# A change to a kernel

A Trainium2 kernel in Tile for eight cores. Each change is traced through the code before it is run; then its result is given, and at the end why.

## The inputs

From the reference program:

~~~python
kernel_name = 'mk_perceiver_d1_seqx_r2_db2112'
~~~

The reference program's inputs, by name, type and shape, before any split over the cores:

~~~text
x: bfloat16 [8, 128, 512]
ctx_1024: bfloat16 [8, 2048, 512]
L0_xattn_Wq: bfloat16 [512, 16, 64]
L0_xattn_bq: bfloat16 [16, 64]
L0_xattn_Wk: bfloat16 [512, 16, 64]
L0_xattn_bk: bfloat16 [16, 64]
L0_xattn_Wv: bfloat16 [512, 16, 64]
L0_xattn_bv: bfloat16 [16, 64]
L0_xattn_Wo: bfloat16 [16, 64, 512]
L0_xattn_bo: bfloat16 [512]
L0_attn_Wq: bfloat16 [512, 512]
L0_attn_bq: bfloat16 [512]
L0_attn_Wk: bfloat16 [512, 512]
L0_attn_bk: bfloat16 [512]
L0_attn_Wv: bfloat16 [512, 512]
L0_attn_bv: bfloat16 [512]
L0_attn_Wo: bfloat16 [512, 512]
L0_attn_bo: bfloat16 [512]
L0_ffn_wg: bfloat16 [512, 8]
L0_ffn_W1: bfloat16 [8, 512, 2048]
L0_ffn_b1: bfloat16 [8, 2048]
L0_ffn_W2: bfloat16 [8, 2048, 512]
L0_ffn_b2: bfloat16 [8, 512]
~~~

## The kernel

This version passes the check below. Parts that the changes do not touch are left out, as marked.

~~~python
import numpy as np
import concourse.bass as bass
from concourse import mybir
BF = mybir.dt.bfloat16
F32 = mybir.dt.float32
AF = mybir.ActivationFunctionType
ALU = mybir.AluOpType
AX = mybir.AxisListType
CORES = ("core_a", "core_b", "hbm")
P = 128
D = 512
S = 2048
F = 2048
E = 8
CAP = 161
CW = 81
CT = ((0, 81), (81, 80))
N_SINK = 20
def input_shard_spec():
    return {
        "x": (CORES, None, None),
        "ctx_1024": (CORES, None, None),
        "L0_ffn_W1": (CORES, None, None),
        "L0_ffn_b1": (CORES, None),
        "L0_ffn_W2": (CORES, None, None),
        "L0_ffn_b2": (CORES, None),
    }
def kernel(tc, ins, outs):
# ... lines 29 to 33 left out
        np.repeat(np.arange(8, dtype=np.float32)[:, None], P, axis=1), name="pid_table"
# ... lines 35 to 39 left out
    ):
        ident = cst.tile([P, P], BF, name="ident")
        nc.gpsimd.memset(ident[:], 1.0)
        nc.gpsimd.affine_select(ident[:], ident[:], [[-1, P]], ALU.is_equal, 0.0, base=0, channel_multiplier=1)
        ones = cst.tile([P, P], BF, name="ones")
        nc.vector.memset(ones[:], 1.0)
        warm = cst.tile([P, 512], BF, name="warm")
        nc.gpsimd.memset(warm[:], 1.0)
        tri = cst.tile([P, P], BF, name="tri")
        nc.gpsimd.affine_select(tri[:], ones[:], [[1, P]], ALU.is_ge, 0.0, base=0, channel_multiplier=-1)
        neghalf = cst.tile([P, 1], F32, name="neghalf")
        nc.vector.memset(neghalf[:], -0.5)
        selp = cst.tile([P, 4, P], BF, name="selp")
        nrm = cst.tile([P, 2, P], BF, name="nrm")
        iota8 = cst.tile([P, 8], BF, name="iota8")
        iotac = cst.tile([P, CAP], BF, name="iotac")
        cidx = cst.tile([P, 16], F32, name="cidx")
        identf = cst.tile([P, P], F32, name="identf")
        def late_constants():
            nc.gpsimd.memset(selp[:], 1.0)
            nc.gpsimd.affine_select(selp[:], selp[:], [[-1, 4], [0, P]], ALU.is_equal, 0.0, base=0, channel_multiplier=1)
            nc.gpsimd.memset(nrm[:], 0.0)
            nc.gpsimd.iota(iota8[:], [[1, 8]], base=0, channel_multiplier=0, allow_small_or_imprecise_dtypes=True)
            nc.gpsimd.iota(iotac[:], [[1, CAP]], base=1, channel_multiplier=0, allow_small_or_imprecise_dtypes=True)
            nc.gpsimd.iota(cidx[:], [[CAP, 8], [CW, 2]], base=1, channel_multiplier=1, allow_small_or_imprecise_dtypes=True)
            nc.gpsimd.tensor_copy(identf[:], ident[:])
        bg_pool = tc.sbuf_pool(name="big", bufs=1)
        with bg_pool as bg:
            ctxT = [bg.tile([P, 4, 512], BF, name="ctxT%d" % c) for c in range(4)]
            wk = bg.tile([P, 4, 1024], BF, name="wk")
            wv = bg.tile([P, 4, 1024], BF, name="wv")
            wq = bg.tile([P, 4, 1024], BF, name="wq")
            xt = cst.tile([P, D], BF, name="xt")
            rows = cst.tile([40, P], BF, name="rows")
            brow = cst.tile([1, 5, D], BF, name="brow")
            pidc = cst.tile([P, 1], F32, name="pidc")
            def cload(c, r0_, r1):
                nc.sync.dma_start_transpose(ctxT[c][:, :, r0_:r1], ctx_d[0, c * 512 + r0_:c * 512 + r1, :])
            def wload(eng, t, nm, c0, c1):
                eng.dma_start(t[:, :, c0:c1],
                              ins[nm].rearrange("(c p) h k -> p c (h k)", p=P)[:, :, c0:c1])
            rowk = cst.tile([8, P], BF, name="rowk")
# ... lines 82 to 89 left out
            r0 = 0
# ... lines 91 to 96 left out
            NB = r0
# ... lines 98 to 102 left out
            wo = wts.tile([P, 8, D], BF, name="wo")
            nc.sync.dma_start(wo[:], ins["L0_xattn_Wo"][:, :, :].rearrange("(b two) k d -> (two k) b d", two=2))
            for i, nm in enumerate(("L0_xattn_bo", "L0_attn_bv", "L0_attn_bo", "L0_attn_bq", "L0_attn_bk")):
                nc.sync.dma_start(brow[:, i, :], ins[nm][:].rearrange("(a d) -> a d", a=1))
            aw = {}
            for nm in ("Wq", "Wk", "Wv", "Wo"):
                aw[nm] = wts.tile([P, 4, D], BF, name="aw" + nm)
                nc.sync.dma_start(aw[nm][:], ins["L0_attn_" + nm].rearrange("(c p) d -> p c d", p=P))
            wg = wts.tile([P, 4, E], BF, name="wg")
            nc.sync.dma_start(wg[:], ins["L0_ffn_wg"].rearrange("(c p) e -> p c e", p=P))
            wact = cst.tile([P, 1], F32, name="wact")
# ... lines 114 to 117 left out
            x1 = sm.tile([P, D], F32, name="x1")
            xn2 = sm.tile([P, D], BF, name="xn2")
            V = bg.tile([P, 16, 16, 65], BF, name="V")
            nc.gpsimd.memset(V[:, :, :, 64:65], 1.0)
            qT = bg.tile([P, 8, P], BF, name="qT")
            sums = sm.tile([P, 16], F32, name="sums")
            def ln_stats(xin, nm):
                st = sm.tile([P, 6], F32, name="st" + nm)
                mv = sm.tile([P, 2], F32, name="mv" + nm)
                rs = sm.tile([P, 2], F32, name="rs" + nm)
                nc.vector.bn_stats(st[:], xin)
                nc.vector.bn_aggr(mv[:], st[:])
                nc.vector.tensor_scalar(rs[:, 0:1], mv[:, 1:2], 1e-5, None, ALU.add)
                nc.gpsimd.tensor_tensor(rs[:, 1:2], rs[:, 0:1], neghalf[:], ALU.pow)
                return mv, rs
            def ln_apply(xin, xn_out, mv, rs):
                for h0 in (0, D // 2):
                    nc.vector.tensor_scalar(xn_out[:, h0:h0 + D // 2], xin[:, h0:h0 + D // 2], mv[:, 0:1], rs[:, 1:2],
                                            ALU.subtract, ALU.mult)
            def layernorm(xin, xn_out, nm):
                mv, rs = ln_stats(xin, nm)
                ln_apply(xin, xn_out, mv, rs)
                return rs
# ... lines 141 to 144 left out
            ):
                bcol = cst.tile([P, 64], F32, name="bcol")
                bcolk = cst.tile([P, 8], F32, name="bcolk")
                bo4 = cst.tile([P, 4, P], BF, name="bo4")
                wg2 = cst.tile([P, 4, 2 * E], BF, name="wg2")
                wog2 = cst.tile([P, 4, 2 * E], BF, name="wog2")
                def bias(nm, j):
                    o = bias_at[nm] + j
                    return bcol[:, o:o + 1]
                xn = bg.tile([P, D], BF, name="xn")
                xnT = bg.tile([P, 4, P], BF, name="xnT")
                KT, PT, AO, AT = {}, {}, {}, {}
                def kproj_mm(hp, sc, parts=((0, 512),)):
                    kps = ps.tile([P, 512], F32, tag="mm", name="kps")
                    for a0, a1 in parts:
                        for k in range(4):
                            nc.tensor.matmul(kps[:, a0:a1], wk[:, k, hp * P:(hp + 1) * P], ctxT[sc][:, k, a0:a1],
                                             start=(k == 0), stop=(k == 3))
                    return kps
                def kproj_out(hp, sc, kps):
                    if sc == 0:
                        KT[hp] = kp.tile([P, S], BF, name="kt")
                    nc.vector.tensor_scalar(KT[hp][:, sc * 512:(sc + 1) * 512], kps[:], bcolk[:, hp:hp + 1], None, ALU.add)
                def kproj(hp, sc):
                    kproj_out(hp, sc, kproj_mm(hp, sc))
                def vproj(hp, sc, eng="v"):
                    pv_ = ps.tile([P, 4, P], F32, tag="mm", name="pv")
# ... lines 172 to 182 left out
                def qproj(g, tag):
                    qp = ps.tile([P, 4, P], F32, tag=tag, name="qp", bufs=1)
                    for i in range(4):
                        hp = g * 4 + i
                        for k in range(4):
                            nc.tensor.matmul(qp[:, i, :], wq[:, k, hp * P:(hp + 1) * P], xnT[:, k, :],
                                             start=(k == 0), stop=(k == 3))
                    o = bias_at["bq"] + g * 4
                    nc.vector.tensor_tensor(qT[:, g * 4:(g + 1) * 4, :], qp[:],
                                            bcol[:, o:o + 4].rearrange("p (b a) -> p b a", a=1).to_broadcast([P, 4, P]),
                                            ALU.add)
                def scores(hp, sgs):
                    if sgs[0] == 0:
                        PT[hp] = pp.tile([P, 2, 16, P], BF, name="pt")
                    for sg in sgs:
                        sp = ps.tile([P, 2, 512], F32, tag="st", name="sp")
# ... lines 199 to 206 left out
                def pv(hp, by_group=False):
                    op = ps.tile([P, 2, 65], F32, tag="o", name="op", bufs=1)
# ... lines 209 to 217 left out
                    rec = sm.tile([P, 2], F32, name="rec", bufs=2)
                    nc.vector.reciprocal(rec[:], op[:, :, 64])
                    AO[hp] = sm.tile([P, 2, 64], BF, name="ao", bufs=2)
                    nc.vector.tensor_tensor(AO[hp][:], op[:, :, 0:64],
                                            rec[:].rearrange("p (h a) -> p h a", a=1).to_broadcast([P, 2, 64]), ALU.mult)
                def attn_t(hp):
                    tp = ps.tile([P, P], BF, tag="o", name="tpa", bufs=1)
                    nc.tensor.transpose(tp[:], AO[hp][:].rearrange("p h d -> p (h d)"), ident[:])
                    AT[hp] = sm.tile([P, P], BF, name="at", bufs=2)
                    nc.vector.tensor_scalar(AT[hp][:], tp[:], bias("bv", hp), None, ALU.add)
                def wo_acc(xo, hp):
                    nc.tensor.matmul(xo[:], AT[hp][:], wo[:, hp, :], start=False, stop=(hp == 7))
                def xo_begin():
                    xo = ps.tile([P, D], F32, tag="xo", name="xo", bufs=1)
                    nc.tensor.matmul(xo[:], ones[0:1, :], brow[:, 0, :], start=True, stop=False)
                    nc.tensor.matmul(xo[:], ident[:], xt[:], start=False, stop=False)
                    return xo
                layernorm(xt, xn, "a")
                with tc.manual_schedule(engines={mybir.EngineType.PE}):
                    wu = ps.tile([P, 512], F32, tag="xo", name="wu", bufs=1)
                    for i in range(34):
                        nc.tensor.matmul(wu[:, 0:P], ones[:], ones[:], start=True, stop=True)
                    bps = ps.tile([P, 64], BF, tag="o", name="bps", bufs=1)
# ... lines 241 to 244 left out
                    for c in range(4):
# ... lines 246 to 252 left out
                        if c == 1:
                            tp = ps.tile([P, 4, P], BF, tag="o", name="tpx", bufs=1)
# ... lines 255 to 257 left out
                            bps = ps.tile([P, 64], BF, tag="o", name="bps", bufs=1)
# ... lines 259 to 265 left out
                    for hp in range(8):
# ... lines 267 to 282 left out
                        if hp == 3:
                            gm = ps.tile([P, E], F32, tag="o", name="gm", bufs=1)
                            for k in range(4):
                                nc.tensor.matmul(gm[:], ones[:], wg[:, k, :], start=(k == 0), stop=(k == 3))
                            gms = sm.tile([P, E], F32, name="gms")
                            nc.scalar.mul(gms[:], gm[:], 1.0 / D)
                            wgc = sm.tile([P, 4, E], F32, name="wgc")
# ... lines 290 to 301 left out
                    ok = sm.tile([P, 16], F32, name="ok")
                    ok2 = sm.tile([P, 16], F32, name="ok2")
                    cnt = sm.tile([P, 1], F32, name="cnt")
                    cntb = sm.tile([P, 1], BF, name="cntb")
# ... lines 306 to 308 left out
                    awoT = sm.tile([P, 4, 4, P], BF, name="awoT")
                    def wo_t(j):
                        tp = ps.tile([P, 4, P], BF, tag="mm", name="tpw")
                        for c in range(4):
                            nc.tensor.transpose(tp[:, c, :], aw["Wo"][:, c, j * P:(j + 1) * P], ident[:])
                        nc.scalar.copy(awoT[:, j], tp[:])
                    def spin(n, w=P):
                        wu = ps.tile([P, 2, 512], F32, tag="st", name="wu")
                        for i in range(n):
                            nc.tensor.matmul(wu[:, 0, 0:w], ones[:], warm[:, 0:w], start=True, stop=True)
# ... lines 319 to 322 left out
                    cps = ps.tile([1, 1], F32, tag="o", name="cps", bufs=1)
# ... lines 324 to 326 left out
                    cint = sm.tile([1, 1], mybir.dt.int32, name="cint")
# ... lines 328 to 332 left out
                    spin(10)
                    wogp = ps.tile([P, 4, 2 * E], F32, tag="mm", name="wogp")
# ... lines 335 to 337 left out
                    wogs = sm.tile([P, 4, 2 * E], F32, name="wogs")
                    nc.scalar.copy(wogs[:], wogp[:])
                good = nc.values_load(cint[:], min_val=0, max_val=2048)
                with tc.If(good != 2048, preferred_fallthrough_block=False):
                    x1b = xo_begin()
                    qz = [sm.tile([P, P], BF, name="qz%d" % h) for h in range(2)]
                    for h in range(2):
                        nc.vector.memset(qz[h][:], 0.0)
                    with tc.For_i(0, 8, 1) as hp:
                        kt = kp.tile([P, S], BF, name="kt")
                        for sc in range(4):
                            kps = ps.tile([P, 512], F32, tag="mm", name="kps")
# ... lines 350 to 354 left out
                        op = ps.tile([P, 2, 65], F32, tag="o", name="op", bufs=1)
                        for h in range(2):
# ... lines 357 to 359 left out
                            mxs = sm.tile([P, 2], F32, name="mxs", bufs=2)
                            for half in range(2):
                                sp = ps.tile([P, 2, 512], F32, tag="st", name="sp")
# ... lines 363 to 367 left out
                            nm_ = sm.tile([P, 1], F32, name="nm", bufs=2)
                            nc.vector.tensor_tensor(nm_[:], mxs[:, 0:1], mxs[:, 1:2], ALU.max)
                            nc.vector.tensor_scalar(nm_[:], nm_[:], -0.125, None, ALU.mult)
                            pn = kp.tile([P, S], BF, name="pn", bufs=1)
# ... lines 372 to 374 left out
                            pt = pp.tile([P, 16, P], BF, name="ptf")
                            for g in range(4):
                                tp = ps.tile([P, 4, P], BF, tag="mm", name="tpf")
# ... lines 378 to 385 left out
                        rec = sm.tile([P, 2], F32, name="recf")
                        nc.vector.reciprocal(rec[:], op[:, :, 64])
                        aof = sm.tile([P, 2, 64], BF, name="aof")
                        nc.vector.tensor_tensor(aof[:], op[:, :, 0:64],
                                                rec[:].rearrange("p (h a) -> p h a", a=1).to_broadcast([P, 2, 64]), ALU.mult)
                        tp = ps.tile([P, P], BF, tag="mm", name="tpg")
                        nc.tensor.transpose(tp[:], aof[:].rearrange("p h d -> p (h d)"), ident[:])
                        atf = sm.tile([P, P], BF, name="atf")
                        nc.vector.tensor_scalar(atf[:], tp[:], bcol[:, bass.ds(hp + bias_at["bv"], 1)], None, ALU.add)
                        nc.tensor.matmul(x1b[:], atf[:], wo[:, bass.ds(hp, 1), :].rearrange("p a d -> p (a d)"),
                                         start=False, stop=True, skip_group_check=True)
                    nc.vector.tensor_copy(x1[:], x1b[:])
                    st2 = sm.tile([P, 6], F32, name="st2")
                    nc.vector.bn_stats(st2[:], x1[:])
                    nc.vector.bn_aggr(mv2[:], st2[:])
                    nc.vector.tensor_scalar(rs2[:, 0:1], mv2[:, 1:2], 1e-5, None, ALU.add)
                    nc.gpsimd.tensor_tensor(rs2[:, 1:2], rs2[:, 0:1], neghalf[:], ALU.pow)
                ln_apply(x1, xn2, mv2, rs2)
                wogf = sm.tile([P, 4, E], F32, name="wogf")
# ... lines 405 to 410 left out
        ):
            w1 = fw.tile([P, 4, F], BF, name="w1")
            w2 = fw.tile([P, 16, D], BF, name="w2")
            nc.sync.dma_start(w1[:], ins["L0_ffn_W1"][0].rearrange("(c p) f -> p c f", p=P))
            nc.sync.dma_start(w2[:], ins["L0_ffn_W2"][0].rearrange("(c p) d -> p c d", p=P))
            x2 = sm.tile([P, D], F32, name="x2")
            x1h = sa.tile([P, D], BF, name="x1h")
            x1l = sa.tile([P, D], BF, name="x1l")
            nc.gpsimd.tensor_copy(x1h[:], x1[:])
            nc.gpsimd.tensor_tensor(x1l[:], x1[:], x1h[:], ALU.subtract)
            with tc.psum_pool(name="ps2", bufs=1) as ps, tc.manual_schedule(engines={mybir.EngineType.PE}):
                def bank(tag, shape, dt=F32):
                    return ps.tile(shape, dt, tag=tag, name=tag)
# ... lines 424 to 430 left out
                wu = bank("g0", [P, 512])
                for i in range(8):
                    nc.tensor.matmul(wu[:, 0:P], ones[:], warm[:, 0:P], start=True, stop=True)
                xnT2 = sa.tile([P, 4, P], BF, name="xnT2")
# ... lines 435 to 438 left out
                sq = sa.tile([P, 4, P], BF, name="sq")
                sk = sa.tile([P, 4, P], BF, name="sk")
# ... lines 441 to 466 left out
                sv = sa.tile([P, 4, 2, 64], F32, name="sv")
                A_T = sa.tile([P, 2, 4, P], BF, name="A_T")
                A_ = sa.tile([P, 2, 4, P], BF, name="A_")
                cm = [sa.tile([P, 4], F32, name="cm%d" % h) for h in range(2)]
                for h in range(2):
                    rps = bank("tp" if h == 0 else "q", [P, P], BF)
                    nc.tensor.transpose(rps[:], nrm[:, h, :], ident[:])
                    rT = sa.tile([P, P], BF, name="rT%d" % h)
# ... lines 475 to 488 left out
                UV = ("q", "ka", "kb", "tp")
                def half_step(M, vec, it, nm, dt):
                    new = []
                    for g in range(4):
                        h, b0 = g // 2, 2 * (g % 2)
                        pu = bank(UV[g], [P, 2])
                        for i in range(2):
                            rhs = ones[:, 0:1] if vec is None else vec[g][:, i:i + 1]
                            nc.tensor.matmul(pu[:, i:i + 1], M[:, h, b0 + i, :], rhs, start=True, stop=True)
                        t = sa.tile([P, 2], dt, name="%s%d" % (nm, g), bufs=2 if dt == BF else 1)
                        with nc.allow_low_precision("sinkhorn scale"):
                            nc.vector.reciprocal(t[:], pu[:])
                        new.append(t)
                    return new
# ... lines 503 to 506 left out
                for it in range(N_SINK):
# ... lines 508 to 515 left out
                    if it in (8, 10):
                        xT = sa.tile([P, 4, P], BF, name="xT%d" % it)
# ... lines 518 to 529 left out
                vs = sa.tile([P, 4, 2, 64], BF, name="vs")
                at2 = sa.tile([P, 4, 2, 64], BF, name="at2")
                ao = [bank("t0", [P, 4, 64]), bank("t1", [P, 4, 64])]
                for g in range(4):
                    h, b0 = g // 2, 2 * (g % 2)
                    nc.vector.tensor_tensor(vs[:, b0:b0 + 2, h, :], sv[:, b0:b0 + 2, h, :],
                                            v[g][:].rearrange("p (b a) -> p b a", a=1).to_broadcast([P, 2, 64]), ALU.mult)
                    for i in range(2):
                        nc.tensor.matmul(ao[h][:, b0 + i, :], A_T[:, h, b0 + i, :], vs[:, b0 + i, h, :], start=True, stop=True)
                for g in range(4):
                    h, b0 = g // 2, 2 * (g % 2)
                    nc.vector.tensor_tensor(at2[:, b0:b0 + 2, h, :], ao[h][:, b0:b0 + 2, :],
                                            u[g][:].rearrange("p (b a) -> p b a", a=1).to_broadcast([P, 2, 64]), ALU.mult)
                aT2 = sa.tile([P, 4, P], BF, name="aT2")
# ... lines 544 to 555 left out
                gl = sa.tile([P, E], F32, name="gl")
                nc.vector.tensor_reduce(gl[:], gp[:].rearrange("p (a e) -> p e a", a=2), AX.X, ALU.add)
                mx = sa.tile([P, 8], F32, name="mx")
                nc.vector.max(mx[:], gl[:])
                mi = sa.tile([P, 8], mybir.dt.uint32, name="mi")
                nc.vector.max_index(mi[:], mx[:], gl[:])
                top = sa.tile([P, 2], BF, name="top")
                nc.vector.tensor_copy(top[:], mi[:, 0:2])
                mv3, rs3 = ln_stats(so, "c")
                nc.scalar.copy(x2[:], so[:])
            ENG = mybir.EngineType
            with tc.psum_pool(name="ps3", bufs=1) as ps, tc.manual_schedule(engines={ENG.PE, ENG.DVE, ENG.Activation}):
                def spin3(n, tag="w3"):
                    wu = ps.tile([P, 512], F32, tag=tag, name="wu3")
                    for i in range(n):
                        nc.tensor.matmul(wu[:], ones[:], warm[:], start=True, stop=True)
                xfh = sa.tile([P, D], BF, name="xfh")
                ln_apply(x2, xfh, mv3, rs3)
                lt8 = sa.tile([P, 8], BF, name="lt8")
                nc.vector.tensor_scalar(lt8[:], iota8[:], pidc[:], None, ALU.is_lt)
                ownoh = sa.tile([P, E], BF, name="ownoh")
                topf = sa.tile([P, 1], F32, name="topf")
                nc.vector.tensor_copy(topf[:], top[:, 0:1])
                nc.vector.tensor_scalar(ownoh[:], iota8[:], topf[:], None, ALU.is_equal)
                allx = sa.tile([P, 8, D], BF, name="allx")
                alltop = sa.tile([P, 8, 2], BF, name="alltop")
                with tc.collective(replica_groups=[list(range(8))], shared_outs=[allx[:], alltop[:]], sems=2) as cc:
                    i2 = cc.remote_dma_broadcast_einops(alltop[:], top[:], remote_sem=cc.sems[1], repeat="R p f -> S p R f")
                    i1 = cc.remote_dma_broadcast_einops(allx[:], xfh[:], remote_sem=cc.sems[0], repeat="R p f -> S p R f")
                    cc.wait_inc(cc.sems[1], i2, acquire=[alltop[:]])
                    spin3(5)
                    me = sa.tile([P, 8], BF, name="me")
                    nc.vector.tensor_scalar(me[:], alltop[:, :, 0], pidc[:], None, ALU.is_equal)
                    rk = ps.tile([P, 8], F32, tag="w1", name="rk")
# ... lines 590 to 592 left out
                    oh = sa.tile([P, 8, E], BF, name="oh")
                    nc.vector.tensor_tensor(oh[:], alltop[:, :, 0:1].to_broadcast([P, 8, E]),
                                            iota8[:].rearrange("p (a e) -> p a e", a=1).to_broadcast([P, 8, E]), ALU.is_equal)
                    slot = sa.tile([P, 8], F32, name="slot")
                    nc.vector.tensor_tensor(slot[:], rk[:], me[:], ALU.mult)
                    prev = sa.tile([P, 8, E], BF, name="prev")
                    nc.vector.tensor_tensor(prev[:], oh[:], lt8[:].rearrange("p (r a) -> p r a", a=1).to_broadcast([P, 8, E]), ALU.mult)
                    prs = sa.tile([P, E], BF, name="prs")
                    with nc.allow_low_precision("exact small counts"):
                        nc.vector.tensor_reduce(prs[:], prev[:].rearrange("p r e -> p e r"), AX.X, ALU.add)
                    rk2 = ps.tile([P, E], F32, tag="w0", name="rk2")
                    nc.tensor.matmul(rk2[:], tri[:], ownoh[:], start=True, stop=False)
                    nc.tensor.matmul(rk2[:], ones[:], prs[:], start=False, stop=True)
                    Sm = [sa.tile([P, CAP], BF, name="Sm%d" % r) for r in range(8)]
                    for r in range(8):
                        nc.vector.tensor_scalar(Sm[r][:], iotac[:], slot[:, r:r + 1], None, ALU.is_equal)
                    rsel = sa.tile([P, E], F32, name="rsel")
                    rank = sa.tile([P, 1], F32, name="rank")
                    nc.vector.tensor_tensor(rsel[:], rk2[:], ownoh[:], ALU.mult)
                    nc.vector.tensor_reduce(rank[:], rsel[:], AX.X, ALU.add)
                    okc = sa.tile([P, 1], F32, name="okc")
                    nc.vector.tensor_scalar(okc[:], rank[:], float(CAP), None, ALU.is_le)
                    loc = sa.tile([P, 1], F32, name="loc")
                    nc.vector.scalar_tensor_tensor(loc[:], topf[:], float(CAP), rank[:], ALU.mult, ALU.add)
                    nc.vector.tensor_tensor(loc[:], loc[:], okc[:], ALU.mult)
                    locr = sa.tile([P, P], F32, name="locr")
                    nc.vector.tensor_scalar(locr[:], ones[:], loc[:], None, ALU.mult)
                    nmx = sa.tile([P, 1], F32, name="nmx")
                    nc.vector.tensor_scalar(nmx[:], mx[:, 0:1], rs3[:, 1:2], -1.0, ALU.mult, ALU.mult)
                    ex = sa.tile([P, E], F32, name="ex")
                    se = sa.tile([P, 1], F32, name="se")
                    nc.scalar.activation(ex[:], gl[:], AF.Exp, bias=nmx[:], scale=rs3[:, 1:2], accum_out=se[:])
                    nc.scalar.activation(wact[:], ones[:, 0:1], AF.Gelu)
                    cw = sa.tile([P, 1], F32, name="cw")
                    nc.vector.reciprocal(cw[:], se[:])
                    spin3(8)
                    cc.wait_inc(cc.sems[0], i1, acquire=[allx[:]])
                xeT = sa.tile([P, 4, CAP], BF, name="xeT")
                xp = [ps.tile([P, CAP], F32, tag="x%d" % k, name="xp") for k in range(4)]
                for r in range(8):
                    for k in range(4):
                        nc.tensor.matmul(xp[k][:], allx[:, r, k * P:(k + 1) * P], Sm[r][:], start=(r == 0), stop=(r == 7))
                for k in range(4):
                    if k % 2 == 0:
                        nc.vector.tensor_copy(xeT[:, k, :], xp[k][:])
                    else:
                        nc.scalar.copy(xeT[:, k, :], xp[k][:])
                lb = ps.tile([P, P], F32, tag="x1", name="lb")
                nc.tensor.matmul(lb[:], locr[:], identf[:], start=True, stop=True)
                locb = sa.tile([P, P], F32, name="locb")
                nc.vector.tensor_copy(locb[:], lb[:])
                SoT = sa.tile([CW, 16, P], BF, name="SoT")
                for i in range(16):
                    nc.vector.tensor_scalar(SoT[:, i, :], locb[0:CW, :], cidx[0:CW, i:i + 1], None, ALU.is_equal)
                hT = sa.tile([P, 16, CAP], BF, name="hT")
                for f in range(16):
                    hp_ = ps.tile([P, CAP], F32, tag="w%d" % (f % 4), name="hp_")
# ... lines 650 to 652 left out
                x3 = sa.tile([P, D], BF, name="x3")
                ysb = [sa.tile([CW, 2, 256], BF, name="ysb%d" % c) for c in range(2)]
                ally = [sa.tile([CW, 8, 2, 256], BF, name="ally%d" % c) for c in range(2)]
                allo = [sa.tile([P, 8, 256], BF, name="allo%d" % c) for c in range(2)]
                for c in range(2):
                    nc.gpsimd.memset(ysb[c][:], 0.0)
                yT = sa.tile([P, 4, CAP], BF, name="yT")
                for k in range(4):
                    yp = ps.tile([P, CAP], F32, tag="x%d" % (2 + k % 2), name="yp")
                    for f in range(16):
                        nc.tensor.matmul(yp[:], w2[:, f, k * P:(k + 1) * P], hT[:, f, :], start=(f == 0), stop=(f == 15))
                    nc.vector.tensor_scalar(yT[:, k, :], yp[:], bias("b2", k), None, ALU.add)
                    if k >= 1:
                        ytrans = k - 1
                        tpy = ps.tile([CW, 2, P], BF, tag="w%d" % (ytrans % 4), name="tpy")
                        for ct, (c0, cn) in enumerate(CT):
                            nc.tensor.transpose(tpy[0:cn, ct, :], yT[:, ytrans, c0:c0 + cn], ident[:])
                        for ct, (c0, cn) in enumerate(CT):
                            nc.vector.tensor_copy(ysb[ytrans // 2][0:cn, ct, (ytrans % 2) * P:(ytrans % 2 + 1) * P], tpy[0:cn, ct, :])
                tpy = ps.tile([CW, 2, P], BF, tag="w3", name="tpy")
                for ct, (c0, cn) in enumerate(CT):
                    nc.tensor.transpose(tpy[0:cn, ct, :], yT[:, 3, c0:c0 + cn], ident[:])
                for ct, (c0, cn) in enumerate(CT):
                    nc.vector.tensor_copy(ysb[1][0:cn, ct, P:2 * P], tpy[0:cn, ct, :])
                with tc.collective(replica_groups=[list(range(8))], shared_outs=[t[:] for t in ally + allo], sems=4) as cc:
                    for c in range(2):
                        i1 = cc.remote_dma_broadcast_einops(ally[c][:], ysb[c][:], remote_sem=cc.sems[c], repeat="R p c f -> S p R c f")
                    spin3(5, "w0")
                    for c in range(2):
                        cc.wait_inc(cc.sems[c], i1, acquire=[ally[c][:]])
                        fo = ps.tile([P, 256], F32, tag="x%d" % c, name="fo")
                        for i in range(16):
                            cn = CT[i % 2][1]
                            nc.tensor.matmul(fo[:], SoT[0:cn, i, :], ally[c][0:cn, i // 2, i % 2, :], start=(i == 0), stop=(i == 15))
                        nc.vector.scalar_tensor_tensor(x3[:, c * 256:(c + 1) * 256], fo[:], cw[:], x2[:, c * 256:(c + 1) * 256],
                                                       ALU.mult, ALU.add)
                        i2 = cc.remote_dma_broadcast_einops(allo[c][:], x3[:, c * 256:(c + 1) * 256], remote_sem=cc.sems[2 + c],
                                                            repeat="R p f -> S p R f")
                    for c in range(2):
                        cc.wait_inc(cc.sems[2 + c], i2, acquire=[allo[c][:]])
                        nc.sync.dma_start(out.rearrange("r p f -> p r f")[:, :, c * 256:(c + 1) * 256], allo[c][:])
~~~

## The check

Each version is built for the chip and then run in the instruction-level simulator with its race detector on. The run must end, and the outputs must be finite and agree with the reference within bounds. A version can fail by a data race, a semaphore race, a deadlock, NaN or inf, wrong values, a read of memory that it has not written, or a refusal by the build. The simulator fills memory that was never written with NaN and refuses most reads of bytes that still belong to an earlier tile. Tile gives a tile its slot at its first write; tiles of one tag take their slots in the order in which the code first writes them, while other ready work may be reordered; a deadlock over slots is found when the kernel is built.

## Change 1, to the kernel above

~~~diff
--- before.py
+++ after.py
@@ -47,8 +47,6 @@
         nc.gpsimd.memset(warm[:], 1.0)
         tri = cst.tile([P, P], BF, name="tri")
         nc.gpsimd.affine_select(tri[:], ones[:], [[1, P]], ALU.is_ge, 0.0, base=0, channel_multiplier=-1)
-        neghalf = cst.tile([P, 1], F32, name="neghalf")
-        nc.vector.memset(neghalf[:], -0.5)
         selp = cst.tile([P, 4, P], BF, name="selp")
         nrm = cst.tile([P, 2, P], BF, name="nrm")
         iota8 = cst.tile([P, 8], BF, name="iota8")
@@ -87,6 +85,8 @@
             nc.scalar.dma_start(rowk[:], ins["L0_xattn_bk"][:, :].flatten().rearrange("(b p) -> b p", p=P))
             wload(nc.scalar, wk, "L0_xattn_Wk", 0, 256)
             nc.scalar.dma_start(xt[:], x_d[0])
+            for i, nm in enumerate(("L0_xattn_bo", "L0_attn_bv", "L0_attn_bo", "L0_attn_bq", "L0_attn_bk")):
+                nc.scalar.dma_start(brow[:, i, :], ins[nm][:].rearrange("(a d) -> a d", a=1))
             r0 = 0
             bias_at = {}
             for key, src, n in (("bq", ins["L0_xattn_bq"][:, :].flatten(), 8), ("bv", ins["L0_xattn_bv"][:, :].flatten(), 8),
@@ -102,8 +102,6 @@
             wload(nc.sync, wq, "L0_xattn_Wq", 512, 1024)
             wo = wts.tile([P, 8, D], BF, name="wo")
             nc.sync.dma_start(wo[:], ins["L0_xattn_Wo"][:, :, :].rearrange("(b two) k d -> (two k) b d", two=2))
-            for i, nm in enumerate(("L0_xattn_bo", "L0_attn_bv", "L0_attn_bo", "L0_attn_bq", "L0_attn_bk")):
-                nc.sync.dma_start(brow[:, i, :], ins[nm][:].rearrange("(a d) -> a d", a=1))
             aw = {}
             for nm in ("Wq", "Wk", "Wv", "Wo"):
                 aw[nm] = wts.tile([P, 4, D], BF, name="aw" + nm)
@@ -115,6 +113,8 @@
             pid = nc.gpsimd.partition_id()
             nc.gpsimd.dma_start(pidc[:], pid_table[bass.ds(pid, 1), :].rearrange("a p -> p a"))
             late_constants()
+            lt8 = cst.tile([P, 8], BF, name="lt8")
+            nc.gpsimd.tensor_scalar(lt8[:], iota8[:], pidc[:], None, ALU.is_lt)
             x1 = sm.tile([P, D], F32, name="x1")
             xn2 = sm.tile([P, D], BF, name="xn2")
             V = bg.tile([P, 16, 16, 65], BF, name="V")
@@ -127,8 +127,7 @@
                 rs = sm.tile([P, 2], F32, name="rs" + nm)
                 nc.vector.bn_stats(st[:], xin)
                 nc.vector.bn_aggr(mv[:], st[:])
-                nc.vector.tensor_scalar(rs[:, 0:1], mv[:, 1:2], 1e-5, None, ALU.add)
-                nc.gpsimd.tensor_tensor(rs[:, 1:2], rs[:, 0:1], neghalf[:], ALU.pow)
+                nc.gpsimd.tensor_scalar(rs[:, 1:2], mv[:, 1:2], 1e-5, -0.5, ALU.add, ALU.pow)
                 return mv, rs
             def ln_apply(xin, xn_out, mv, rs):
                 for h0 in (0, D // 2):
@@ -227,10 +226,11 @@
                     nc.vector.tensor_scalar(AT[hp][:], tp[:], bias("bv", hp), None, ALU.add)
                 def wo_acc(xo, hp):
                     nc.tensor.matmul(xo[:], AT[hp][:], wo[:, hp, :], start=False, stop=(hp == 7))
-                def xo_begin():
+                def xo_begin(full=True):
                     xo = ps.tile([P, D], F32, tag="xo", name="xo", bufs=1)
-                    nc.tensor.matmul(xo[:], ones[0:1, :], brow[:, 0, :], start=True, stop=False)
-                    nc.tensor.matmul(xo[:], ident[:], xt[:], start=False, stop=False)
+                    nc.tensor.matmul(xo[:], ident[:], xt[:], start=True, stop=False)
+                    if full:
+                        nc.tensor.matmul(xo[:], ones[0:1, :], brow[:, 0, :], start=False, stop=False)
                     return xo
                 layernorm(xt, xn, "a")
                 with tc.manual_schedule(engines={mybir.EngineType.PE}):
@@ -255,7 +255,7 @@
                             for k in range(4):
                                 nc.tensor.transpose(tp[:, k, :], xn[:, k * P:(k + 1) * P], ident[:])
                             nc.vector.tensor_copy(xnT[:], tp[:])
-                            bps = ps.tile([P, 64], BF, tag="o", name="bps", bufs=1)
+                            bps = ps.tile([P, 64], BF, tag="xo", name="bps2", bufs=1)
                             nc.tensor.transpose(bps[:, 0:NB], rows[:], ident[0:NB, 0:NB])
                             nc.vector.tensor_copy(bcol[:, 0:NB], bps[:, 0:NB])
                             o = bias_at["bo2"]
@@ -330,7 +330,7 @@
                     mv2, rs2 = ln_stats(xo, "b")
                     nc.scalar.copy(x1[:], xo[:])
                     nc.vector.tensor_copy(cint[:], cps[:])
-                    spin(10)
+                    spin(12)
                     wogp = ps.tile([P, 4, 2 * E], F32, tag="mm", name="wogp")
                     for c in range(4):
                         for j in range(4):
@@ -339,7 +339,7 @@
                     nc.scalar.copy(wogs[:], wogp[:])
                 good = nc.values_load(cint[:], min_val=0, max_val=2048)
                 with tc.If(good != 2048, preferred_fallthrough_block=False):
-                    x1b = xo_begin()
+                    x1b = xo_begin(False)
                     qz = [sm.tile([P, P], BF, name="qz%d" % h) for h in range(2)]
                     for h in range(2):
                         nc.vector.memset(qz[h][:], 0.0)
@@ -393,13 +393,13 @@
                         atf = sm.tile([P, P], BF, name="atf")
                         nc.vector.tensor_scalar(atf[:], tp[:], bcol[:, bass.ds(hp + bias_at["bv"], 1)], None, ALU.add)
                         nc.tensor.matmul(x1b[:], atf[:], wo[:, bass.ds(hp, 1), :].rearrange("p a d -> p (a d)"),
-                                         start=False, stop=True, skip_group_check=True)
+                                         start=False, stop=False, skip_group_check=True)
+                    nc.tensor.matmul(x1b[:], ones[0:1, :], brow[:, 0, :], start=False, stop=True, skip_group_check=True)
                     nc.vector.tensor_copy(x1[:], x1b[:])
                     st2 = sm.tile([P, 6], F32, name="st2")
                     nc.vector.bn_stats(st2[:], x1[:])
                     nc.vector.bn_aggr(mv2[:], st2[:])
-                    nc.vector.tensor_scalar(rs2[:, 0:1], mv2[:, 1:2], 1e-5, None, ALU.add)
-                    nc.gpsimd.tensor_tensor(rs2[:, 1:2], rs2[:, 0:1], neghalf[:], ALU.pow)
+                    nc.gpsimd.tensor_scalar(rs2[:, 1:2], mv2[:, 1:2], 1e-5, -0.5, ALU.add, ALU.pow)
                 ln_apply(x1, xn2, mv2, rs2)
                 wogf = sm.tile([P, 4, E], F32, name="wogf")
                 nc.gpsimd.tensor_tensor(wogf[:], wogs[:, :, 0:E], wogs[:, :, E:2 * E], ALU.add)
@@ -428,9 +428,6 @@
                                      skip_group_check=True)
                     nc.tensor.matmul(pk[b // 2][:, b % 2, :], brow[:, 4, b * P:(b + 1) * P], ones[0:1, :],
                                      start=(b % 2 == 0), stop=False, skip_group_check=True)
-                wu = bank("g0", [P, 512])
-                for i in range(8):
-                    nc.tensor.matmul(wu[:, 0:P], ones[:], warm[:, 0:P], start=True, stop=True)
                 xnT2 = sa.tile([P, 4, P], BF, name="xnT2")
                 tp = bank("tp", [P, 4, P], BF)
                 for k in range(4):
@@ -488,18 +485,16 @@
                     nc.vector.tensor_copy(A_[:, h], tp[:])
                 UV = ("q", "ka", "kb", "tp")
                 def half_step(M, vec, it, nm, dt):
-                    new = []
+                    t = sa.tile([P, 2, 4], dt, name=nm, bufs=2 if dt == BF else 1)
                     for g in range(4):
                         h, b0 = g // 2, 2 * (g % 2)
                         pu = bank(UV[g], [P, 2])
                         for i in range(2):
-                            rhs = ones[:, 0:1] if vec is None else vec[g][:, i:i + 1]
+                            rhs = ones[:, 0:1] if vec is None else vec[:, h, b0 + i:b0 + i + 1]
                             nc.tensor.matmul(pu[:, i:i + 1], M[:, h, b0 + i, :], rhs, start=True, stop=True)
-                        t = sa.tile([P, 2], dt, name="%s%d" % (nm, g), bufs=2 if dt == BF else 1)
                         with nc.allow_low_precision("sinkhorn scale"):
-                            nc.vector.reciprocal(t[:], pu[:])
-                        new.append(t)
-                    return new
+                            nc.vector.reciprocal(t[:, h, b0:b0 + 2], pu[:])
+                    return t
                 v = None
                 so = None
                 gp = None
@@ -530,16 +525,14 @@
                 vs = sa.tile([P, 4, 2, 64], BF, name="vs")
                 at2 = sa.tile([P, 4, 2, 64], BF, name="at2")
                 ao = [bank("t0", [P, 4, 64]), bank("t1", [P, 4, 64])]
-                for g in range(4):
-                    h, b0 = g // 2, 2 * (g % 2)
-                    nc.vector.tensor_tensor(vs[:, b0:b0 + 2, h, :], sv[:, b0:b0 + 2, h, :],
-                                            v[g][:].rearrange("p (b a) -> p b a", a=1).to_broadcast([P, 2, 64]), ALU.mult)
-                    for i in range(2):
-                        nc.tensor.matmul(ao[h][:, b0 + i, :], A_T[:, h, b0 + i, :], vs[:, b0 + i, h, :], start=True, stop=True)
-                for g in range(4):
-                    h, b0 = g // 2, 2 * (g % 2)
-                    nc.vector.tensor_tensor(at2[:, b0:b0 + 2, h, :], ao[h][:, b0:b0 + 2, :],
-                                            u[g][:].rearrange("p (b a) -> p b a", a=1).to_broadcast([P, 2, 64]), ALU.mult)
+                def scaled(dst, src, w, h):
+                    nc.vector.tensor_tensor(dst, src, w[:, h, :].rearrange("p (b a) -> p b a", a=1).to_broadcast([P, 4, 64]), ALU.mult)
+                for h in range(2):
+                    scaled(vs[:, :, h, :], sv[:, :, h, :], v, h)
+                    for b in range(4):
+                        nc.tensor.matmul(ao[h][:, b, :], A_T[:, h, b, :], vs[:, b, h, :], start=True, stop=True)
+                for h in range(2):
+                    scaled(at2[:, :, h, :], ao[h][:], u, h)
                 aT2 = sa.tile([P, 4, P], BF, name="aT2")
                 for half in range(2):
                     tp = bank("ka" if half == 0 else "q", [P, 2, P], BF)
@@ -561,6 +554,13 @@
                 nc.vector.max_index(mi[:], mx[:], gl[:])
                 top = sa.tile([P, 2], BF, name="top")
                 nc.vector.tensor_copy(top[:], mi[:, 0:2])
+                topf = sa.tile([P, 1], F32, name="topf")
+                nc.vector.tensor_copy(topf[:], top[:, 0:1])
+                ownoh = sa.tile([P, E], BF, name="ownoh")
+                nc.vector.tensor_scalar(ownoh[:], iota8[:], topf[:], None, ALU.is_equal)
+                wu = bank("kb", [P, 512])
+                for i in range(3):
+                    nc.tensor.matmul(wu[:], ones[:], warm[:], start=True, stop=True)
                 mv3, rs3 = ln_stats(so, "c")
                 nc.scalar.copy(x2[:], so[:])
             ENG = mybir.EngineType
@@ -569,21 +569,18 @@
                     wu = ps.tile([P, 512], F32, tag=tag, name="wu3")
                     for i in range(n):
                         nc.tensor.matmul(wu[:], ones[:], warm[:], start=True, stop=True)
-                xfh = sa.tile([P, D], BF, name="xfh")
-                ln_apply(x2, xfh, mv3, rs3)
-                lt8 = sa.tile([P, 8], BF, name="lt8")
-                nc.vector.tensor_scalar(lt8[:], iota8[:], pidc[:], None, ALU.is_lt)
-                ownoh = sa.tile([P, E], BF, name="ownoh")
-                topf = sa.tile([P, 1], F32, name="topf")
-                nc.vector.tensor_copy(topf[:], top[:, 0:1])
-                nc.vector.tensor_scalar(ownoh[:], iota8[:], topf[:], None, ALU.is_equal)
-                allx = sa.tile([P, 8, D], BF, name="allx")
+                xfh = [sa.tile([P, 256], BF, name="xfh%d" % c) for c in range(2)]
+                for c in range(2):
+                    nc.vector.tensor_scalar(xfh[c][:], x2[:, c * 256:(c + 1) * 256], mv3[:, 0:1], rs3[:, 1:2],
+                                            ALU.subtract, ALU.mult)
+                allx = [sa.tile([P, 8, 256], BF, name="allx%d" % c) for c in range(2)]
                 alltop = sa.tile([P, 8, 2], BF, name="alltop")
-                with tc.collective(replica_groups=[list(range(8))], shared_outs=[allx[:], alltop[:]], sems=2) as cc:
-                    i2 = cc.remote_dma_broadcast_einops(alltop[:], top[:], remote_sem=cc.sems[1], repeat="R p f -> S p R f")
-                    i1 = cc.remote_dma_broadcast_einops(allx[:], xfh[:], remote_sem=cc.sems[0], repeat="R p f -> S p R f")
-                    cc.wait_inc(cc.sems[1], i2, acquire=[alltop[:]])
-                    spin3(5)
+                with tc.collective(replica_groups=[list(range(8))], shared_outs=[allx[0][:], allx[1][:], alltop[:]], sems=3) as cc:
+                    i2 = cc.remote_dma_broadcast_einops(alltop[:], top[:], remote_sem=cc.sems[2], repeat="R p f -> S p R f")
+                    for c in range(2):
+                        i1 = cc.remote_dma_broadcast_einops(allx[c][:], xfh[c][:], remote_sem=cc.sems[c], repeat="R p f -> S p R f")
+                    cc.wait_inc(cc.sems[2], i2, acquire=[alltop[:]])
+                    spin3(4)
                     me = sa.tile([P, 8], BF, name="me")
                     nc.vector.tensor_scalar(me[:], alltop[:, :, 0], pidc[:], None, ALU.is_equal)
                     rk = ps.tile([P, 8], F32, tag="w1", name="rk")
@@ -625,18 +622,17 @@
                     nc.scalar.activation(wact[:], ones[:, 0:1], AF.Gelu)
                     cw = sa.tile([P, 1], F32, name="cw")
                     nc.vector.reciprocal(cw[:], se[:])
-                    spin3(8)
-                    cc.wait_inc(cc.sems[0], i1, acquire=[allx[:]])
-                xeT = sa.tile([P, 4, CAP], BF, name="xeT")
-                xp = [ps.tile([P, CAP], F32, tag="x%d" % k, name="xp") for k in range(4)]
-                for r in range(8):
-                    for k in range(4):
-                        nc.tensor.matmul(xp[k][:], allx[:, r, k * P:(k + 1) * P], Sm[r][:], start=(r == 0), stop=(r == 7))
-                for k in range(4):
-                    if k % 2 == 0:
-                        nc.vector.tensor_copy(xeT[:, k, :], xp[k][:])
-                    else:
-                        nc.scalar.copy(xeT[:, k, :], xp[k][:])
+                    spin3(3)
+                    xeT = sa.tile([P, 4, CAP], BF, name="xeT")
+                    xp = [ps.tile([P, CAP], F32, tag="x%d" % k, name="xp") for k in range(4)]
+                    for c in range(2):
+                        cc.wait_inc(cc.sems[c], i1, acquire=[allx[c][:]])
+                        for r in range(8):
+                            for k in range(2):
+                                nc.tensor.matmul(xp[2 * c + k][:], allx[c][:, r, k * P:(k + 1) * P], Sm[r][:],
+                                                 start=(r == 0), stop=(r == 7))
+                        nc.vector.tensor_copy(xeT[:, 2 * c, :], xp[2 * c][:])
+                        nc.scalar.copy(xeT[:, 2 * c + 1, :], xp[2 * c + 1][:])
                 lb = ps.tile([P, P], F32, tag="x1", name="lb")
                 nc.tensor.matmul(lb[:], locr[:], identf[:], start=True, stop=True)
                 locb = sa.tile([P, P], F32, name="locb")
@@ -650,44 +646,54 @@
                     for k in range(4):
                         nc.tensor.matmul(hp_[:], w1[:, k, f * P:(f + 1) * P], xeT[:, k, :], start=(k == 0), stop=(k == 3))
                     nc.scalar.activation(hT[:, f, :], hp_[:], AF.Gelu, bias=bias("b1", f))
-                x3 = sa.tile([P, D], BF, name="x3")
-                ysb = [sa.tile([CW, 2, 256], BF, name="ysb%d" % c) for c in range(2)]
-                ally = [sa.tile([CW, 8, 2, 256], BF, name="ally%d" % c) for c in range(2)]
+                x3 = [sa.tile([P, 256], BF, name="x3%d" % c) for c in range(2)]
+                ysb = [sa.tile([CW, 2, P], BF, name="ysb%d" % k) for k in range(4)]
+                ally = [sa.tile([CW, 8, 2, P], BF, name="ally%d" % k) for k in range(4)]
                 allo = [sa.tile([P, 8, 256], BF, name="allo%d" % c) for c in range(2)]
-                for c in range(2):
-                    nc.gpsimd.memset(ysb[c][:], 0.0)
+                for k in range(4):
+                    nc.gpsimd.memset(ysb[k][:], 0.0)
                 yT = sa.tile([P, 4, CAP], BF, name="yT")
-                for k in range(4):
-                    yp = ps.tile([P, CAP], F32, tag="x%d" % (2 + k % 2), name="yp")
-                    for f in range(16):
+                def y_mm(yp, k, f0, f1):
+                    for f in range(f0, f1):
                         nc.tensor.matmul(yp[:], w2[:, f, k * P:(k + 1) * P], hT[:, f, :], start=(f == 0), stop=(f == 15))
-                    nc.vector.tensor_scalar(yT[:, k, :], yp[:], bias("b2", k), None, ALU.add)
-                    if k >= 1:
-                        ytrans = k - 1
-                        tpy = ps.tile([CW, 2, P], BF, tag="w%d" % (ytrans % 4), name="tpy")
-                        for ct, (c0, cn) in enumerate(CT):
-                            nc.tensor.transpose(tpy[0:cn, ct, :], yT[:, ytrans, c0:c0 + cn], ident[:])
-                        for ct, (c0, cn) in enumerate(CT):
-                            nc.vector.tensor_copy(ysb[ytrans // 2][0:cn, ct, (ytrans % 2) * P:(ytrans % 2 + 1) * P], tpy[0:cn, ct, :])
-                tpy = ps.tile([CW, 2, P], BF, tag="w3", name="tpy")
-                for ct, (c0, cn) in enumerate(CT):
-                    nc.tensor.transpose(tpy[0:cn, ct, :], yT[:, 3, c0:c0 + cn], ident[:])
-                for ct, (c0, cn) in enumerate(CT):
-                    nc.vector.tensor_copy(ysb[1][0:cn, ct, P:2 * P], tpy[0:cn, ct, :])
-                with tc.collective(replica_groups=[list(range(8))], shared_outs=[t[:] for t in ally + allo], sems=4) as cc:
+                def y_t(k):
+                    tpy = ps.tile([CW, 2, P], BF, tag="w%d" % (k % 4), name="tpy")
+                    for ct, (c0, cn) in enumerate(CT):
+                        nc.tensor.transpose(tpy[0:cn, ct, :], yT[:, k, c0:c0 + cn], ident[:])
+                    for ct, (c0, cn) in enumerate(CT):
+                        nc.vector.tensor_copy(ysb[k][0:cn, ct, :], tpy[0:cn, ct, :])
+                def combine(fo, k, i0, i1):
+                    c0 = (k % 2) * P
+                    for i in range(i0, i1):
+                        cn = CT[i % 2][1]
+                        nc.tensor.matmul(fo[:, c0:c0 + P], SoT[0:cn, i, :], ally[k][0:cn, i // 2, i % 2, :],
+                                         start=(i == 0 and k % 2 == 0), stop=(i == 15), skip_group_check=True)
+                with tc.collective(replica_groups=[list(range(8))], shared_outs=[t[:] for t in ally + allo], sems=6) as cc:
+                    def send(k):
+                        return cc.remote_dma_broadcast_einops(ally[k][:], ysb[k][:], remote_sem=cc.sems[k], repeat="R p c f -> S p R c f")
+                    for k in range(4):
+                        yp = ps.tile([P, CAP], F32, tag="x%d" % (2 + k % 2), name="yp")
+                        y_mm(yp, k, 0, 7)
+                        if k >= 1:
+                            y_t(k - 1)
+                            i1 = send(k - 1)
+                        y_mm(yp, k, 7, 16)
+                        nc.vector.tensor_scalar(yT[:, k, :], yp[:], bias("b2", k), None, ALU.add)
+                    fo = [ps.tile([P, 256], F32, tag="x%d" % c, name="fo") for c in range(2)]
+                    cc.wait_inc(cc.sems[0], i1, acquire=[ally[0][:]])
+                    combine(fo[0], 0, 0, 8)
+                    y_t(3)
+                    send(3)
+                    combine(fo[0], 0, 8, 16)
+                    for k in range(1, 4):
+                        cc.wait_inc(cc.sems[k], i1, acquire=[ally[k][:]])
+                        combine(fo[k // 2], k, 0, 16)
+                        if k % 2:
+                            c = k // 2
+                            nc.vector.scalar_tensor_tensor(x3[c][:], fo[c][:], cw[:], x2[:, c * 256:(c + 1) * 256],
+                                                           ALU.mult, ALU.add)
+                            i2 = cc.remote_dma_broadcast_einops(allo[c][:], x3[c][:], remote_sem=cc.sems[4 + c],
+                                                                repeat="R p f -> S p R f")
                     for c in range(2):
-                        i1 = cc.remote_dma_broadcast_einops(ally[c][:], ysb[c][:], remote_sem=cc.sems[c], repeat="R p c f -> S p R c f")
-                    spin3(5, "w0")
-                    for c in range(2):
-                        cc.wait_inc(cc.sems[c], i1, acquire=[ally[c][:]])
-                        fo = ps.tile([P, 256], F32, tag="x%d" % c, name="fo")
-                        for i in range(16):
-                            cn = CT[i % 2][1]
-                            nc.tensor.matmul(fo[:], SoT[0:cn, i, :], ally[c][0:cn, i // 2, i % 2, :], start=(i == 0), stop=(i == 15))
-                        nc.vector.scalar_tensor_tensor(x3[:, c * 256:(c + 1) * 256], fo[:], cw[:], x2[:, c * 256:(c + 1) * 256],
-                                                       ALU.mult, ALU.add)
-                        i2 = cc.remote_dma_broadcast_einops(allo[c][:], x3[:, c * 256:(c + 1) * 256], remote_sem=cc.sems[2 + c],
-                                                            repeat="R p f -> S p R f")
-                    for c in range(2):
-                        cc.wait_inc(cc.sems[2 + c], i2, acquire=[allo[c][:]])
+                        cc.wait_inc(cc.sems[4 + c], i2, acquire=[allo[c][:]])
                         nc.sync.dma_start(out.rearrange("r p f -> p r f")[:, :, c * 256:(c + 1) * 256], allo[c][:])
~~~

### Trace

1. Hunks, in order.
- `neghalf` goes.
- The five `brow` loads move from `nc.sync` to `nc.scalar`.
- `lt8` moves to `cst`, written by GpSimd after `late_constants()`.
- `ln_stats` and the `If` branch use one GpSimd `tensor_scalar` (add, pow).
- `xo_begin(full)` puts the `xt` matmul first; the branch adds `brow` after its loop.
- The second `bps` moves from tag `o` to `xo`.
- `spin(10)` becomes 12; the eight `g0` warm-up matmuls go.
- `half_step` returns one `[P, 2, 4]` tile; `scaled` handles whole heads.
- `topf` and `ownoh` move earlier; three matmuls fill bank `kb`.
- `xfh` and `allx` split in two, with 3 semaphores; their consumer moves inside the collective.
- `x3` splits in two, `ysb` and `ally` in four, with 6 semaphores; the projection moves inside; `fo` is accumulated by column halves.

2. `brow` and constants. `brow` is allocated in `cst` before the moved loop, and the sources are bias rows of 512 elements, so shapes agree. Tile orders the readers on the loads, whichever queue issues them. `lt8` reads `iota8`, written by the iota inside `late_constants()`, and `pidc`, written by the DMA one line above. All operands are SBUF, legal for GpSimd. Its later reader is `prev`, by the same Python name. Values are `iota8 < pid`, as before.

3. `nc.gpsimd.tensor_scalar(rs[:, 1:2], mv[:, 1:2], 1e-5, -0.5, ALU.add, ALU.pow)` computes (var + 1e-5)^-0.5, the former value. `mv` is SBUF, written by `bn_aggr`. Does anything read `rs[:, 0:1]`, now unwritten? Printed readers are `rs[:, 1:2]` in `ln_apply` and `rs3[:, 1:2]` in the two `xfh` instructions, `nmx` and the Exp. No printed reader touches column 0 or `neghalf`.

4. `xo_begin`. Full path: `ident × xt` with `start=True`, then `brow` with `start=False`; the same sum. Branch: `xt` with start, eight loop matmuls with `start=False, stop=False`, then `brow` with `stop=True`, then `tensor_copy` out. All write the whole `[P, 512]` bank, so every bit is set by the first. The Trainium skill's PSUM page says `last_mm` has no effect on the sum. `bo` is added once in each path.

5. `bps2` on tag `xo`, bufs=1. First writers in order: `wu` (34 matmuls), `bps2` at c == 1, then `xo`. `bps2` waits for `wu` to be released; the printed writers of `wu` end before the c loop. Its readers include the `bcol[:, 0:NB]` copy on VectorE, which needs nothing later from PE. A write to the old `wu` or an `xo_begin()` ahead of c == 1 would matter; lines 241 to 252 are partly left out, so this is not decided there. The printed order closes.

6. `half_step`. g=0: h=0, b0=0, writes `t[:, 0, 0:2]`; g=1: `t[:, 0, 2:4]`; g=3: `t[:, 1, 2:4]`. All eight columns are written. The next call reads `vec[:, h, b0 + i:b0 + i + 1]`, `[P, 1]`, at the same index pair. With two BF buffers, a new tile needs the one from two calls back of that name, whose matmuls come earlier on PE; no cycle. Can an F32 tile with bufs=1 block? Its readers are `scaled`, and no later half step needs a slot of it in the printed lines. The calls themselves are left out.

7. `scaled`. `w[:, h, :]` is `[P, 4]`, broadcast to `[P, 4, 64]`; `sv[:, :, h, :]`, `vs[:, :, h, :]` and `ao[h][:]` have the same shape. Each has at most one PSUM input. The four matmuls per head write disjoint 64-column ranges of one bank, each `start=True`. Does a later start harm an earlier result? Bits are cleared, not data, and each range has a single matmul, so no.

8. Bank `kb` fill: `[P, 512]` F32 is 2048 bytes, one bank. If `so` or `gp` held `kb`, the PE would wait for readers on VectorE or ScalarE that do not need `wu`; no cycle. `topf` reads `top`, written just above; `ownoh` reads `topf` and `iota8`.

9. First collective. `xfh[c]` is `[P, 256]`, sent into `allx[c]` `[P, 8, 256]`. Semaphores 0 and 1 carry the halves, 2 carries `alltop`. `wait_inc(cc.sems[2], i2…)` matches its send. c=0 writes `xp[0]`, `xp[1]` from columns 0:128, 128:256 of half 0; c=1 writes `xp[2]`, `xp[3]`. Each `xp` has its own tag, start at r=0, stop at r=7. The copies fill `xeT` 0, 1, 2, 3. `lb` on `x1` then waits for the ScalarE copy of `xp[1]`, already earlier on its queue.

10. Projection loop. k=0: `yp` on `x2`, f 0..15, then `yT[:, 0]`. k=1: `yp` on `x3`, f 0..6, transposes of `yT[:, 0]` into `w0`, send(0), f 7..15. k=3: `y_t(2)`, send(2). The open `yp` group sits in an `x` bank, `tpy` in a `w` bank, so no start clears it. VectorE order: `yT0`, `ysb0`, `yT1`, `ysb1`, `yT2`, `ysb2`, `yT3`, `ysb3`; PE produces in that order. Row 80 of chunk 1 in `ysb[k]` is covered by the memset.

11. `combine`. fo[0], k=0, i=0 has `start=True` on columns 0:128, clearing bits over the whole bank. k=1, i=0 has `start=False` on 128:256: are stale bits there? They were cleared by k=0's start and nothing else writes that bank, so it overwrites, then i=1..15 add. The k=0 columns keep their data. fo[1] repeats with k=2, 3. Both groups span all 128 partitions, and disjoint columns are what the skill's PSUM page requires.

12. Waits. send(0..2) precede `wait_inc(cc.sems[0], i1…)`, so no core waits on semaphore 0 before its own send. send(3) follows `y_t(3)`, which needs only `yT3` and combine 0..7, hence every core's send(0): no ring. The result of send(3) is dropped, so `wait_inc(cc.sems[3], i1…)` is passed the value that send(2) returned. Could that wait count wrongly? Every send has one shape, and the earlier code passed the result of the second send for semaphore 0, so the argument need not be the result of that semaphore's own send. Could the wait be placed ahead of send(3)? In the text it follows it, and both name `ally[3]`, an overlap for dependency tracking; the builder's internals are not printed, so a residue stays. Each semaphore serves one send per core, so no foreign increment can satisfy it.

13. Output. `x3[c]` is written after k=1 and k=3, sent to `allo[c]` on semaphores 4 and 5; six are allocated. Split tiles keep the earlier byte totals.

14. Weighing: nothing printed fails. The riskiest new access is columns 128:256 of `fo` without a start, closed by `start=(i == 0 and k % 2 == 0)` clearing the bank. The leftover doubts are the stale `i1` for semaphore 3 (a hang) and the unseen use of `wu` beside `bps2`. The forecast is a pass.

Verdict before the run: it passes the check (chance of passing: 75 in 100).

### Result

The version was refused by the build.

~~~text
AssertionError: tensor_scalar on nc.gpsimd: op0=add and op1=pow must each be one of bypass, add, subtract, mult, max, min, is_equal, is_gt, is_ge, is_le, is_lt, the Pool engine's TENSOR_SCALAR op set (neuron-cc: NCC_IXCG966 "Instruction engine check failed (Pool)"; a bit-vector op pair is a Vector-engine-only form there, NCC_IBIR766). not_equal and the bit-vector ops run on nc.vector.tensor_scalar; divide, pow, mod and abs_max on neither engine's tensor_scalar
~~~

## Trying a fix

The message refuses a `tensor_scalar` on `nc.gpsimd` with `op0=add` and `op1=pow`: `add` is in the Pool set, `pow` is not, and `pow` runs on neither engine's `tensor_scalar`. Two lines carry this pair: the new line in `ln_stats`, which the build meets first through `layernorm(xt, xn, "a")`, and its twin for `rs2` inside the `If`. Each came from folding an add and a power into one instruction. Step 3 checked the value and not the opcode. A repair can take the power from an accepted instruction: the passing kernel used `nc.gpsimd.tensor_tensor` with `ALU.pow` on a constant tile, and for that form `neghalf` returns. The add may stay on GpSimd, which keeps the move off VectorE; moving both operations to VectorE would not make `pow` legal.

~~~diff
--- before.py
+++ after.py
@@ -48,4 +48,6 @@
         tri = cst.tile([P, P], BF, name="tri")
         nc.gpsimd.affine_select(tri[:], ones[:], [[1, P]], ALU.is_ge, 0.0, base=0, channel_multiplier=-1)
+        neghalf = cst.tile([P, 1], F32, name="neghalf")
+        nc.vector.memset(neghalf[:], -0.5)
         selp = cst.tile([P, 4, P], BF, name="selp")
         nrm = cst.tile([P, 2, P], BF, name="nrm")
@@ -128,5 +130,6 @@
                 nc.vector.bn_stats(st[:], xin)
                 nc.vector.bn_aggr(mv[:], st[:])
-                nc.gpsimd.tensor_scalar(rs[:, 1:2], mv[:, 1:2], 1e-5, -0.5, ALU.add, ALU.pow)
+                nc.gpsimd.tensor_scalar(rs[:, 0:1], mv[:, 1:2], 1e-5, None, ALU.add)
+                nc.gpsimd.tensor_tensor(rs[:, 1:2], rs[:, 0:1], neghalf[:], ALU.pow)
                 return mv, rs
             def ln_apply(xin, xn_out, mv, rs):
@@ -400,5 +403,6 @@
                     nc.vector.bn_stats(st2[:], x1[:])
                     nc.vector.bn_aggr(mv2[:], st2[:])
-                    nc.gpsimd.tensor_scalar(rs2[:, 1:2], mv2[:, 1:2], 1e-5, -0.5, ALU.add, ALU.pow)
+                    nc.gpsimd.tensor_scalar(rs2[:, 0:1], mv2[:, 1:2], 1e-5, None, ALU.add)
+                    nc.gpsimd.tensor_tensor(rs2[:, 1:2], rs2[:, 0:1], neghalf[:], ALU.pow)
                 ln_apply(x1, xn2, mv2, rs2)
                 wogf = sm.tile([P, 4, E], F32, name="wogf")
~~~

Both `pow` pairs are gone; `add` is in the printed set, and the `tensor_tensor` form passed before. Column 0 of `rs` is written before it is read, and `neghalf` costs 32 bytes a partition. The build stopped early, so later parts are untested: the use of tag `xo` by `bps2` beside left-out lines, the column halves of `fo`, and the reused `i1` for semaphore 3. These keep the forecast a moderate pass. Chance of passing: 72 in 100.

The patched version passed the check.

The run confirms that the refusal is gone and that nothing behind it fails this check; the patched version was not run on a chip. The patch cures the fault for the check. It gives up the one-instruction form and the removal of `neghalf`, and keeps the add on GpSimd. The add on VectorE, as before the change, was another place. That `layernorm(xt, xn, "a")` is met first is only likely, since lines are left out.

## Why change 1 failed

What decides the case is that the build accepts an ALU op by engine and by instruction form together, so `ALU.pow` is open to GpSimd in one form and closed in another. The message gives the closed form, and the kernel that passed before the change gives the open one. Before the change, the power went through `tensor_tensor` with `neghalf` as exponent, and only the addition of `1e-5` was a `tensor_scalar`. The new `lt8` instruction uses a listed op and stays.

On a chip. The build refuses this version, so no program exists and nothing reaches a chip.

The trace in hindsight. Step 3 went wrong. It checked the value, the memory and the unwritten column 0, and never asked whether `pow` is allowed in a GpSimd `tensor_scalar`. Step 2 likewise called the `lt8` instruction legal from its memory alone; there the op happens to be listed. The printed hint was the old form: `pow` was issued as `tensor_tensor` against a memset tile `neghalf`, although a scalar exponent would have been shorter. That is a hint, not the rule, which a reader had to know.

Step 12 left a doubt about the stale `i1` on semaphore 3. The patched version keeps that line and passed. By the tools' source, `cc.wait_inc` in its default form holds no engine; here this core's later uses of `ally[3]` wait for the count. The doubt of step 5 about `bps2` and `wu` is in the patched version too, and the check found no fault there. Step 14's "nothing printed fails" is false.

To carry over. When a change fuses two instructions into one, or moves an op into another instruction form or onto another engine, check each ALU op against that engine and that form. On GpSimd, `pow` accepted in `tensor_tensor` says nothing about `pow` in `tensor_scalar`.
